# A change to a kernel

A Trainium2 kernel in raw Bass. Each change is traced through the code before it is run; then its result is given, and at the end why.

## The inputs

The reference program's inputs, by name, type and shape:

~~~text
L0_attn_x: float32 [4, 512, 128]
L0_attn_w_qkv: float32 [384, 128]
L0_attn_b_qkv: float32 [384]
L0_attn_w_out: float32 [128, 128]
L0_attn_b_out: float32 [128]
L0_ffn_Wg: float32 [128, 8]
L0_ffn_W1: float32 [8, 128, 256]
L0_ffn_b1: float32 [8, 256]
L0_ffn_W2: float32 [8, 256, 128]
L0_ffn_b2: float32 [8, 128]
L0_c: float32 [4, 128]
L0_wmod: float32 [128, 768]
L1_attn_Wq: float32 [128, 128]
L1_attn_Wk: float32 [128, 128]
L1_attn_Wv: float32 [128, 128]
L1_attn_Wo: float32 [128, 128]
L1_attn_bo: float32 [128]
L1_attn_betas: float32 [1, 4, 1, 1]
L1_attn_mem: float32 [4, 32, 32]
L1_attn_z: float32 [4, 32, 1]
L1_ffn_Wqkv: float32 [6, 128, 3072]
L1_ffn_q_scale: float32 [6, 64]
L1_ffn_k_scale: float32 [6, 64]
L1_ffn_Wo: float32 [6, 1024, 128]
L1_ffn_ln_g: float32 [6, 128]
L1_ffn_ln_b: float32 [6, 128]
L1_ffn_W1: float32 [6, 128, 682]
L1_ffn_b1: float32 [6, 682]
L1_ffn_W2: float32 [6, 341, 128]
L1_ffn_b2: float32 [6, 128]
L1_c: float32 [4, 128]
L1_wmod: float32 [128, 768]
~~~

## The kernel

This version passes the check below. Parts that the changes do not touch are left out, as marked.

~~~python
import math
from contextlib import ExitStack
import numpy as np
import concourse.bass as bass
from concourse import mybir
F32 = mybir.dt.float32
F32R = mybir.dt.float32r
BF16 = mybir.dt.bfloat16
ALU = mybir.AluOpType
ACT = mybir.ActivationFunctionType
AX = mybir.AxisListType
P = 128
B = 4
S = 512
# ... lines 15 to 20 left out
DEPTH, HL, DL, WIN = 6, 16, 64, 32
INNER = HL * DL
PAIRS = HL // 2
DI = int(P * 4 * 2 / 3)
CH = [(0, P), (P, P), (2 * P, DI - 2 * P)]
FFC = len(CH)
# ... lines 27 to 31 left out
def shape_constants():
# ... lines 33 to 44 left out
    half = np.arange(0, DL, 2, dtype=f)
# ... lines 46 to 63 left out
class Chain:
    def __init__(self, eng, sem, base=0):
        self.eng, self.sem, self.base, self.n = eng, sem, base, 0
# ... lines 67 to 69 left out
    def mark(self, ins):
        ins.then_inc(self.sem, 1)
# ... lines 72 to 75 left out
NMAX = 2 * H0 * T
# ... lines 77 to 80 left out
def build(nc, ins, out):
    ctx = ExitStack()
    with ctx:
        def sb(name, shape, dt=F32):
            return ctx.enter_context(nc.sbuf_tensor(name, shape, dt))
        def here():
            return (nc.sbuf_base + 31) // 32 * 32
        def sem(name):
            return ctx.enter_context(nc.semaphore(name))
        ident = sb("ident", [P, P])
        biases_at = here()
# ... lines 92 to 112 left out
        wqkv_at = here()
        QstB = nc.alloc_sbuf_tensor_at("QstB", [P, G, S], F32R, offset=wqkv_at)
        KstB = nc.alloc_sbuf_tensor_at("KstB", [P, G, S], F32R, offset=wqkv_at + 4 * G * S)
        wqkv = sb("wqkv", [P, 3, INNER])
        w_lo = nc.alloc_sbuf_tensor_at("w_lo", [P, 3, INNER], F32R, offset=wqkv_at)
        w_hi = (sb("wq_hi", [P, INNER], F32R), sb("wk_hi", [P, INNER], F32R),
                nc.alloc_sbuf_tensor_at("wv_hi", [P, INNER], F32R, offset=biases_at))
        assert here() >= wqkv_at + 8 * G * S
# ... lines 121 to 127 stand in the diff
        lcol = sb("lcol", [P, DEPTH, 9])
        rtab = sb("rtab", [P, 4, T, DL])
# ... lines 130 to 138 stand in the diff
        mv = sb("mv", [P, T, 2])
        rstd = sb("rstd", [P, T])
        xs_hi = sb("xs_hi", [P, S], F32R)
        tmp = xcur[:, 1, :]
        slab_at = here()
        slab = sb("slab", [P, (2 * G + 2) * S])
        Qst = nc.alloc_sbuf_tensor_at("Qst", [P, G, S], F32R, offset=slab_at)
# ... lines 146 to 151 stand in the diff
                self.at = 0
            def take(self, *shape, part=P):
                n = int(np.prod(shape))
                v = arena[0:part, self.at:self.at + n]
                self.at += n
                assert self.at <= ARENA, self.at
                if len(shape) == 2:
                    v = v.rearrange("p (a b) -> p a b", b=shape[1])
                if len(shape) == 3:
                    v = v.rearrange("p (a b c) -> p a b c", b=shape[1], c=shape[2])
                return v
# ... lines 163 to 170 left out
        pt_at = a.at
# ... lines 172 to 183 left out
        setup.at = pt_at
# ... lines 185 to 211 left out
        xsF, hB = xcur[:, 0, :], hT[:, 0, :]
# ... lines 213 to 223 left out
        Ex = a.take(HL, 2 * WIN)
        mx = a.take(HL)
        sm = a.take(HL)
# ... lines 227 to 233 stand in the diff
        fin = rb.rearrange("p k n -> p (k n)").rearrange("p (b s) -> p b s", b=B)
        fout = ra.rearrange("p r k n -> p (r k n)")[:, 0:B * S].rearrange("p (b s) -> p b s", b=B)
        pj = ctx.enter_context(nc.psum_tensor("pj", [P, 2, S], F32))
# ... lines 237 to 247 left out
        ld_q, ld_k, ld_v, ld_wo, ld_ff = sem("ld_q"), sem("ld_k"), sem("ld_v"), sem("ld_wo"), sem("ld_ff")
# ... lines 249 to 280 left out
        qk_tr, qk_cp, sc_mm, t_sub, e_exp, ri_ok = (
            sem("qk_tr"), sem("qk_cp"), sem("sc_mm"), sem("t_sub"), sem("e_exp"), sem("ri_ok"))
        e_tr, on_ok, on_tr = sem("e_tr"), sem("on_ok"), sem("on_tr")
# ... lines 284 to 289 stand in the diff
            sem("lnb_in"), sem("lnb_var"), sem("lnb_rstd"), sem("lnb_norm"), sem("lnb_back"), sem("lnb_out"))
        masked, tab_ok = sem("masked"), sem("tab_ok")
        x_fin, f_tr, f_cp = sem("x_fin"), sem("f_tr"), sem("f_cp")
# ... lines 293 to 296 left out
        LNB = (lnb_in, lnb_var, lnb_rstd, lnb_norm, lnb_back, lnb_out, lnb_bn, lnb_ag)
# ... lines 298 to 312 left out
        def wait(eng, s_, v_):
            if v_ > 0:
                eng.wait_ge(s_, v_)
        block = ctx.enter_context(nc.Block())
        N_CONST = []
        NB = DEPTH * B
        NTILE = NB * T
        def LC(m, k, w=P):
            return lcol[0:w, m // B, k:k + 1]
        class Slot:
            def __init__(self, l, b, t):
# ... lines 324 to 327 left out
                self.later = 0 < l < DEPTH
# ... lines 329 to 345 left out
        TA, TZ, MY, MZ = NTILE - 2, NTILE - 1, NB - 2, NB - 1
# ... lines 347 to 351 left out
        def _(sp):
            def load(dst, src, late=0):
                sp.dma_start(dst, src, allow_slow_non_contiguous=True).then_inc((ld_const, ld_mid, ld_late)[late], 16)
                N_CONST.append(late)
            x_v = ins["L0_attn_x"].rearrange("b (t p) k -> b p t k", p=P)
            def load_x(b):
                sp.dma_start(rows(b), x_v[b]).then_inc(ld_x[b], 16)
# ... lines 359 to 368 left out
            sp.wait_ge(zeroed, 1)
            for j in range(2):
                for c in range(3):
                    load(bst[c * GW:(c + 1) * GW, 0, j, :],
                         ins["L0_attn_b_qkv"][j * P:(j + 1) * P].rearrange("(g r) -> r g", g=G), 1)
            load(bv[:, :], ins["L0_attn_b_qkv"][2 * P:3 * P].partition_broadcast(P), 1)
            load(bout[:, 0:1], ins["L0_attn_b_out"].unsqueeze(1), 1)
            load(bout[:, 1:2], ins["L1_attn_bo"].unsqueeze(1), 1)
            load(hm[:, :], ins["hm"], 1)
            load(alibi, ins["alibi"], 1)
            for b in range(1, B):
                load_x(b)
            load(wg[:, :], ins["L0_ffn_Wg"], 2)
            load(mw1, ins["L0_ffn_W1"].rearrange("e k h -> k e h"), 2)
            load(mw2, ins["L0_ffn_W2"].rearrange("e (c k) n -> k e c n", c=2), 2)
            for c in range(2):
                load(mb1[:, :, c], ins["L0_ffn_b1"][:, c * P:(c + 1) * P].rearrange("e k -> k e"), 2)
            load(mb2[:, :], ins["L0_ffn_b2"], 2)
            load(rev[:, :, :], ins["rev"], 2)
            load(causal, ins["causal"], 2)
            sp.wait_ge(zeroed, 3)
            for h in range(H1):
                load(memz[h * D1:(h + 1) * D1, h * D1:(h + 1) * D1], ins["L1_attn_mem"][h], 2)
                load(memz[h * D1:(h + 1) * D1, P + h:P + h + 1], ins["L1_attn_z"][h], 2)
            load(wmask[:, :, :], ins["wmask"], 2)
            load(rot[:, :, :, :], ins["rot"], 2)
            load(qks[:, 0, 0:DEPTH, :], ins["L1_ffn_q_scale"].partition_broadcast(P), 2)
            load(qks[:, 1, 0:DEPTH, :], ins["L1_ffn_k_scale"].partition_broadcast(P), 2)
            for k, n in enumerate(("L1_ffn_ln_g", "L1_ffn_ln_b", "L1_ffn_b2")):
                load(lcol[:, :, k], ins[n].rearrange("l k -> k l"), 2)
            for k, (o, n) in enumerate(CH):
                for part_ in range(2):
                    load(lcol[0:n, :, 3 + 3 * part_ + k],
                         ins["L1_ffn_b1"][:, part_ * DI + o:part_ * DI + o + n].rearrange("l k -> k l"), 2)
            w_v = ins["L1_ffn_Wo"].rearrange("l (p k) n -> l k p n", k=P)
            def qkv_weights(l, k):
                wait(sp, pj_mm, (l * (T * B) - 1) * 6 + 2 + 2 * k)
                sp.dma_start(wqkv[:, k, :],
                             ins["L1_ffn_Wqkv"][l:l + 1, :, k * INNER:(k + 1) * INNER]
                             .rearrange("a k n -> (a k) n")).then_inc(LD_W[k], 16)
            def wo_weights(l):
# ... lines 410 to 419 stand in the diff
                                 ).then_inc(ld_ff, 16)
            def windows(g, t):
                sp.wait_ge(v_cp, g * 2 + 2)
                wait(sp, o_mm, g - 1)
                for u in range(2):
                    f = slice(u * S, (u + 1) * S)
                    for w in range(1, G):
                        sp.dma_start(V2[u * DL:(u + 1) * DL, t % 2, w, :],
                                     Vt[(w - 1) * WIN:(w + 1) * WIN, t, f]).then_inc(v2_in[t % 2], 16)
                    sp.dma_start(V2[u * DL + WIN:(u + 1) * DL, t % 2, 0, :], Vt[0:WIN, t, f]
                                 ).then_inc(v2_in[t % 2], 16)
                    if t > 0:
                        sp.dma_start(V2[u * DL:u * DL + WIN, t % 2, 0, :], Vt[P - WIN:P, t - 1, f]
                                     ).then_inc(v2_in[t % 2], 16)
            def slot(s_):
                l, b, t, g = s_.l, s_.b, s_.t, s_.g
                if s_.later and b == 0 and t == 0:
                    qkv_weights(l, 2)
                layer_end = s_.ahead is not None and b == B - 1 and t == T - 1
                if layer_end:
                    qkv_weights(l + 1, 0)
                if s_.later and b == 0 and t == 2:
# ... lines 442 to 447 stand in the diff
                    ff_weights(l)
            def gate_spread(b):
                sp.wait_ge(s_ev, b + 1)
                sp.dma_start(gate_mem[b], sT[0:NE, :]).then_inc(gate_out, 16)
                if b == 0:
                    sp.wait_ge(pv_done, B * H0 // 4)
                if b >= 2:
                    sp.wait_ge(m_sc, (b - 1) * NE)
                sp.wait_ge(gate_out, b * 16 + 16)
                for n in range(TURNED, NE):
                    sp.dma_start(gate_rows[:, b % 2, n - TURNED, :], gate_mem[b, n].partition_broadcast(P)
# ... lines 459 to 461 left out
            sp.wait_ge(scores, B * H0 * T + 3 * H1 * T)
            for k in range(3):
                sp.dma_start(wqkv[:, k, :], ins["L1_ffn_Wqkv"][0, :, k * INNER:(k + 1) * INNER]
# ... lines 465 to 470 stand in the diff
            windows(TZ, T - 1)
            out_v = out.rearrange("b (t p) k -> b p t k", p=P)
            for b in range(B):
                sp.wait_ge(f_cp, b + 1)
                sp.dma_start(out_v[b], fout[:, b, :].rearrange("p (t k) -> p t k", k=P)).then_inc(st_out, 16)
            sp.wait_ge(st_out, 16 * B)
# ... lines 477 to 482 left out
        def _(pe):
            def mm(o, l, r, start=True, stop=True, **k):
                return nc.tensor.matmul(o, l, r, start=start, stop=stop, **k)
# ... lines 486 to 521 left out
            def stack(k, b, i, bank):
                mm(bank, wst[:, k, i % 2, i // 2, :], H(b)).then_inc(st_mm, 1)
# ... lines 524 to 535 left out
            def mem_query(b, bank):
                mm(bank, wT[:, 4, :], H(b)).then_inc(qk_mm, 1)
# ... lines 538 to 551 left out
            def out_project(k, b, bank):
                pe.wait_ge(of_ev, k * B + b + 1)
                mm(bank, wT[:, 4 * k + 3, :], OS[b % 2]).then_inc(prj, 1)
# ... lines 555 to 622 left out
            def first_layer(h):
# ... lines 624 to 626 left out
                if b < B - 1:
# ... lines 628 to 639 left out
                    for f, i in enumerate(FILL.get(r, ())):
                        if f == 0:
                            pe.wait_ge(st_lo, made(0, b + 1) + i)
                        else:
                            wait(pe, o_tok, h // 4 - 1)
# ... lines 645 to 670 left out
            def up(j):
                b, n = divmod(j, NE)
                for c in range(2):
                    if j >= 1:
                        pe.wait_ge(m_relu, j * 2 - 1 + c)
                    mm(pj[:, c], mw1[:, n, c * P:(c + 1) * P], H(b)).then_inc(m_h, 1)
# ... lines 677 to 834 left out
            def project(g, t, c):
                if c < 2:
                    wait(pe, v_cp, g * 2 - 1 + c)
# ... lines 838 to 843 left out
                mm(pj[:, c % 2], xs_lo[:, x_], w_hi[k][:, w_], start=False).then_inc(pj_mm, 1)
# ... lines 845 to 868 left out
            def window_scores(g, t, i):
# ... lines 870 to 872 left out
                for pr in range(4 * i, 4 * i + 4):
                    for u in range(2):
                        d = slice(u * DL, (u + 1) * DL)
                        for w in range(G):
                            last = mm(sc[w * WIN:(w + 1) * WIN, u, pr * 2 * WIN:(pr + 1) * 2 * WIN],
# ... lines 878 to 882 left out
            def values(n, g, t, i):
# ... lines 884 to 886 left out
                wait(pe, on_ok, g)
                for pr in range(4 * i, 4 * i + 4):
                    for u in range(2):
                        d = slice(u * DL, (u + 1) * DL)
                        for w in range(G):
                            q = slice(w * WIN, (w + 1) * WIN)
                            last = mm(oo[q, u, pr * DL:(pr + 1) * DL], PT[d, pr, q],
                                      V2[d, t % 2, w, pr * DL:(pr + 1) * DL], skip_group_check=True)
# ... lines 895 to 903 stand in the diff
                n2, t2 = (n, t - 2) if t >= 2 else (n - 1, t + 2)
                weighted_ = min(g - 2, NTILE)
# ... lines 906 to 929 left out
                def values_(i):
                    if i == 0 and s_.mw is not None:
                        pe.wait_ge(y_att, s_.mw * T + s_.iw + 1)
                    if i == 0 and t == 0 and m2 is not None:
                        pe.wait_ge(lnb_out, m2 + 1)
                    if i == 0 and t >= 1 and m2 is not None:
                        pe.wait_ge(ff_ev, m2 * FFC + t)
# ... lines 937 to 943 left out
                def wo_quarter(m, i):
                    pe.wait_ge(o_cp, (m * T + i + 1) * 2)
                    tok = slice(i * P, (i + 1) * P)
                    for p_ in range(PAIRS):
                        last = mm(oo[:, 1, tok], wo[:, p_, :], oT[:, p_, tok], start=(p_ == 0),
                                  stop=(p_ == PAIRS - 1))
# ... lines 950 to 955 stand in the diff
                    last.then_inc(w2_mm, 1)
                if b == 0 and t == 0:
                    pe.wait_ge(wl_ok[0], l + 1)
                queries(0)
                if s_.mw is not None:
                    if b == 0 and t == 3:
                        pe.wait_ge(ld_wo, l * 16 + 16)
                    if t >= 1 and m2 is not None:
                        pe.wait_ge(gelu_ev, m2 * FFC + t)
                    wait(pe, on_ok, g - 2)
                    wo_quarter(s_.mw, s_.iw)
                if t == 3 and m1 is not None:
                    pe.wait_ge(t_sub, g - 1)
                    pe.wait_ge(xs_f, m1 + 1)
# ... lines 970 to 975 left out
                if t == 3 and m2 is not None:
                    ff_down(m2)
# ... lines 978 to 1000 left out
                    window_scores(g - 1, (t - 1) % T, 0)
                if d_:
# ... lines 1003 to 1009 stand in the diff
                    pe.wait_ge(on_ok, g - 1)
                    norm_back(LNB, LNB_BANKS[1], m1)
# ... lines 1012 to 1021 left out
            def last_out_project(lo, hi):
                tok = slice(lo * P, hi * P)
                for p_ in range(PAIRS):
                    last = mm(oo[:, 0 if lo == 1 else 1, tok], wo[:, p_, :], oT[:, p_, tok], start=(p_ == 0),
                              stop=(p_ == PAIRS - 1))
                last.then_inc(wo_mm, 1)
            def last_down(m):
                for k, (o, w) in enumerate(CH):
                    pe.wait_ge(ff_ev, m * FFC + k + 1)
                    last = mm(LAST_DOWN[m], w2[0:w, k, :], fa[0:w, k, :], start=(k == 0), stop=(k == FFC - 1))
# ... lines 1032 to 1038 stand in the diff
                    pe.wait_ge(qk_cp, TZ * 4 + j + 1)
                    turn_probs(TA, j)
                values(NB - 1, TA, T - 2, 0)
# ... lines 1042 to 1058 left out
                ff_up(MY, 1, LAST_FF[MY][1])
# ... lines 1060 to 1064 left out
                pe.wait_ge(ff_ev, MY * FFC + 1)
                ff_up(MY, 2, LAST_FF[MY][2])
                pe.wait_ge(xs_f, MZ + 1)
# ... lines 1068 to 1074 stand in the diff
                last_down(MZ)
                final(B - 1)
            run_slots(slot)
            drain()
        @block.vector
        def _(ve):
            v = nc.vector
            def ln_stats(sems, bank, k, entered):
                if entered is not None:
# ... lines 1084 to 1091 left out
            def ln_apply(sems, bank, k):
                ve.wait_ge(sems[2], k + 1)
                for t in range(T):
                    last = v.tensor_scalar(xn[:, t, :], bank[:, t * P:(t + 1) * P], mv[:, t, 0:1],
                                           rstd[:, t:t + 1], ALU.subtract, ALU.mult)
# ... lines 1097 to 1117 left out
            v.tensor_tensor(cw[:, 2], cw[:, 0], cT[:, :, :], ALU.mult).then_inc(silu_d, 1)
# ... lines 1119 to 1157 left out
            def low(k, b, i, bank):
# ... lines 1159 to 1162 left out
                v.scalar_tensor_tensor(out=dst, in0=bank[q], scalar=bst[q, k, j, g_:g_ + 1],
                                       in1=dst, op0=ALU.add, op1=ALU.subtract).then_inc(st_lo, 1)
# ... lines 1165 to 1182 left out
            def elu_sum(b):
                ve.wait_ge(elu_e, b + 1)
                v.scalar_tensor_tensor(out=sqT, in0=qTs, scalar=0.0, in1=eq_, op0=ALU.max,
                                       op1=ALU.add).then_inc(elu_s, 1)
# ... lines 1187 to 1202 left out
            def mix(b):
# ... lines 1204 to 1210 left out
                v.tensor_tensor(o_, o_, AM(b), ALU.add).then_inc(mixed, 1)
            def add_out(k, b, bank):
# ... lines 1213 to 1216 left out
                v.tensor_tensor(X(b), X(b), tmp[:, :], ALU.add).then_inc(x_add, 1)
# ... lines 1218 to 1233 left out
            def heads(k, h0, h1, first, each):
                nh, hb, sbs, gb = places(k)
                bias = (alibi, causal)[k]
# ... lines 1237 to 1299 left out
            def route_in(b, bank):
# ... lines 1301 to 1303 left out
                v.tensor_tensor(R[0], lg, wide(0), ALU.subtract).then_inc(lg_sub, 1)
# ... lines 1305 to 1322 left out
            def route_out(b):
# ... lines 1324 to 1327 left out
                v.tensor_tensor(R[11 + b % 2], R[10], wide(5), ALU.mult).then_inc(routed, 1)
            def add_experts(b):
                ve.wait_ge(m_y, (b + 1) * NE)
                ch.do(v.tensor_scalar(tmp[:, :], oo[:, 0], modT[:, b, GB:GB + 1], None, ALU.mult))
                v.tensor_tensor(X(b), X(b), tmp[:, :], ALU.add).then_inc(x_add, 1)
            def experts():
                for j in range(NE * B):
# ... lines 1335 to 1350 left out
                    v.tensor_tensor(hsc[:, j % 2], hes[:, j % 2], gate.unsqueeze(1).broadcast_to([P, 2, S]),
                                    ALU.mult).then_inc(m_sc, 1)
# ... lines 1353 to 1454 left out
            def rotate(g, t, c):
                k, hf = c // 2, c % 2
                wait(ve, sum_ok, g * 2 + k - 1)
# ... lines 1458 to 1463 left out
                v.tensor_tensor(ra[:, t % 2, k, co].rearrange("p (h u d) -> p h u d", u=2, d=DL // 2), src,
                                tc_.unsqueeze(1).broadcast_to(wide), ALU.mult)
                v.tensor_tensor(rb[:, k, co].rearrange("p (h u d) -> p h u d", u=2, d=DL // 2),
                                src[:, :, ::-1, :], ts_.unsqueeze(1).broadcast_to(wide), ALU.mult
                                ).then_inc(rot_ev, 1)
            def lengths(g, c):
                k, hf = c // 2, c % 2
                v.tensor_reduce(ss[:, k, hf * PAIRS:(hf + 1) * PAIRS, 0],
                                sq[:, c % 2].rearrange("p (h d) -> p h d", d=DL), AX.X, ALU.add
                                ).then_inc(ss_ok, 1)
            def clamp(g, k):
                ve.wait_ge(ss_ok, g * 4 + 2 * k + 2)
                wait(ve, qk_rdy, g * 2 - 2 + k + 1)
                v.tensor_reduce(rr[:, k, :], ss[:, k, :, :], AX.X, ALU.max).then_inc(r_ok, 1)
            def soft1(g):
# ... lines 1479 to 1482 left out
                v.tensor_tensor(Tm.rearrange("p (a u) b -> p u a b", u=2),
                                sc[:, :, :].rearrange("p u (a b) -> p u a b", b=2 * WIN),
                                mx.rearrange("p (u a) -> p u a", u=2).unsqueeze(3)
                                .broadcast_to([P, 2, PAIRS, 2 * WIN]), ALU.subtract).then_inc(t_sub, 1)
            def row_sums(g):
                ve.wait_ge(e_exp, g + 1)
                v.tensor_reduce(sm, Ex, AX.X, ALU.add).then_inc(sm_ok, 1)
# ... lines 1490 to 1492 left out
            def weighted(g):
                ve.wait_ge(ri_ok, g + 1)
                wait(ve, on_tr, g * 2)
                ve.wait_ge(o_mm, g + 1)
                v.tensor_tensor(On.rearrange("p (a u d) -> p u a d", u=2, d=DL),
                                oo[:, :, :].rearrange("p u (a d) -> p u a d", d=DL),
                                ri.rearrange("p (a u) -> p u a", u=2).unsqueeze(3)
                                .broadcast_to([P, 2, PAIRS, DL]), ALU.mult).then_inc(on_ok, 1)
            def weights_low(l, k):
                ve.wait_ge(wh_ok[k], l + 1)
                v.tensor_tensor(w_lo[:, k, :], wqkv[:, k, :], w_hi[k][:, :], ALU.subtract).then_inc(wl_ok[k], 1)
            def ff_gate(m, k, bank):
# ... lines 1505 to 1511 stand in the diff
                def add_attention():
                    part = YT[:, s_.yw:s_.yw + P]
                    ve.wait_ge(wo_mm, s_.mw * T + s_.iw + 1)
                    v.tensor_tensor(part, oo[:, 1, s_.iw * P:(s_.iw + 1) * P], part, ALU.add).then_inc(y_att, 1)
                if b == 0 and t == 0:
                    ve.wait_ge(tab_ok, l * 2 + 1)
                wait(ve, qk_tr, (g - 2) * 4 + 2)
                if t >= 1 and m2 is not None:
                    ff_gate(m2, t - 1, oo)
                rotate(g, t, 0)
                if t == 3 and m1 is not None:
                    ln_stats(LNB, LNB_BANKS[0], m1, m1)
                if s_.mw is not None:
# ... lines 1525 to 1535 left out
                if t == 3 and m1 is not None:
                    ln_apply(LNB, LNB_BANKS[0], m1)
                if t == 3 and m2 is not None:
                    y = YT[:, s_.y2:s_.y2 + S]
                    ve.wait_ge(w2_mm, m2 + 1)
                    v.scalar_tensor_tensor(out=y, in0=sc[:, 0], scalar=LC(m2, 2), in1=y,
                                           op0=ALU.add, op1=ALU.add).then_inc(y_ff, 1)
                if b == 0 and t == 0:
                    ve.wait_ge(tab_ok, l * 2 + 2)
                wait(ve, qk_tr, (g - 2) * 4 + 4)
# ... lines 1546 to 1563 left out
            def final_sum(b):
# ... lines 1565 to 1567 left out
                v.scalar_tensor_tensor(out=fin[:, b, :], in0=YT[:, b * S:(b + 1) * S],
                                       scalar=modT[:, b, 6 + GB:7 + GB], in1=XT[:, b * S:(b + 1) * S],
                                       op0=ALU.mult, op1=ALU.add).then_inc(x_fin, 1)
# ... lines 1571 to 1573 left out
            def last_attention(lo, hi):
                b = (B - 1) * S
                part = YT[:, b + lo * P:b + hi * P]
                ve.wait_ge(wo_mm, MZ * T + lo + 1)
                v.tensor_tensor(part, oo[:, 0 if lo == 1 else 1, lo * P:hi * P], part, ALU.add).then_inc(y_att, 1)
            def last_sum(m):
                b = m % B * S
                ve.wait_ge(w2_mm, m + 1)
                v.scalar_tensor_tensor(out=YT[:, b:b + S], in0=LAST_DOWN[m], scalar=LC(m, 2),
                                       in1=YT[:, b:b + S], op0=ALU.add, op1=ALU.add).then_inc(y_ff, 1)
# ... lines 1584 to 1613 left out
        def _(ac):
            def act(o, i, f, **k):
                return nc.scalar.activation(o, i, f, **k)
# ... lines 1617 to 1623 left out
            def ln_finish(sems, bank, k, scale, bias, dst):
                ac.wait_ge(sems[4], k + 1)
                act(dst, bank, ACT.Identity, scale=scale, bias=bias).then_inc(sems[5], 1)
# ... lines 1627 to 1639 left out
            def mem_query(b, bank):
                ac.wait_ge(qk_mm, b + 1)
                act(qTs, bank, ACT.Copy).then_inc(qk_ev, 1)
# ... lines 1643 to 1645 left out
            def out_copy(k, b, bank):
                ac.wait_ge(of_tr, k * B + b + 1)
                act(OS[b % 2], bank, ACT.Copy).then_inc(of_ev, 1)
            def group_out(k, g):
# ... lines 1650 to 1653 left out
                act(OTs, oo[:, 0], ACT.Copy).then_inc(o_copied, 1)
            def heads(k, h0, h1, each):
                nh, hb, sbs, gb = places(k)
                for h in range(h0, h1 + 1):
                    for i in range(T):
# ... lines 1659 to 1670 left out
                        if h < h1:
# ... lines 1672 to 1675 left out
                            act(Pr[:, n % 4, 0:w], Ssb[:, n % 4, 0:w], ACT.Exp, scale=-1.0,
                                bias=nmax[:, n % NMAX:n % NMAX + 1], **kept).then_inc(probs, 1)
# ... lines 1678 to 1769 left out
            def weights_high(l, k):
                ac.wait_ge(LD_W[k], l * 16 + 16)
                act(w_hi[k][:, :], wqkv[:, k, :], ACT.Copy).then_inc(wh_ok[k], 1)
# ... lines 1773 to 1780 left out
            def table(g, l, k):
                ac.wait_ge(tabs, l + 1)
                wait(ac, rot_ev, g * 4 - 2 + 2 * k)
                act(rtab[:, 2 * k:2 * k + 2], rnext[:, 2 * k:2 * k + 2], ACT.Copy).then_inc(tab_ok, 1)
# ... lines 1785 to 1787 left out
            def copy_v(g, t, c):
                ac.wait_ge(pj_mm, g * 6 + c + 5)
                act(Vt[:, t, :].rearrange("p (u a d) -> p a u d", u=2, d=DL)[:, 4 * c:4 * c + 4],
                    pj[:, c].rearrange("p (a u d) -> p a u d", u=2, d=DL), ACT.Copy).then_inc(v_cp, 1)
# ... lines 1792 to 1796 left out
            def take_qk_part(g, t, j):
                ac.wait_ge(qk_tr, g * 4 + j + 1)
                src = tr[:, j % 2].rearrange("p (a b) -> p a b", b=DL)
                at = j % 2 * DL
                dst = qT[:, :, at:at + DL] if j < 2 else kT[:, :, WIN + t * P + at:WIN + t * P + at + DL]
                act(dst, src, ACT.Copy).then_inc(qk_cp, 1)
            def mask(g, t):
                wait(ac, t_sub, g)
                act(sc[:, :, :].rearrange("p u (a b) -> p (u a) b", b=2 * WIN),
                    wmask[:, 1 if t == 0 else 0, :].unsqueeze(1).broadcast_to([P, HL, 2 * WIN]), ACT.Copy
                    ).then_inc(masked, 1)
            def take_probs(g, j):
                ac.wait_ge(e_tr, g * 2 + j + 1)
                if j == 0:
                    wait(ac, o_mm, g)
                act(PT[:, 4 * j:4 * j + 4, :], tr[:, j].rearrange("p (a b) -> p a b", b=P), ACT.Copy
                    ).then_inc(pt_cp, 1)
            def take_out(g, t, j):
# ... lines 1815 to 1824 stand in the diff
                g2, t2 = g - 2, (t - 2) % T
                layer_end = s_.ahead is not None and b == B - 1 and t == T - 1
                wait(ac, ss_ok, g * 4 - 1)
# ... lines 1828 to 1830 left out
                if s_.later and b == 0 and t == 0:
                    weights_high(l, 1)
                    table(g, l, 1)
                if d_:
                    ac.wait_ge(t_sub, g - 1)
                    wait(ac, e_tr, g2 * 2)
                    wait(ac, sm_ok, g2)
# ... lines 1838 to 1840 left out
                wait(ac, ss_ok, g * 4)
# ... lines 1842 to 1850 left out
                if s_.later and b == 0 and t == 0:
# ... lines 1852 to 1860 left out
                if c_ and t == 3:
                    if m2 is not None:
                        ac.wait_ge(y_ff, m2 + 2)
                    if m1 is not None:
                        ac.wait_ge(lnb_norm, m1 + 1)
# ... lines 1866 to 1872 left out
                if s_.ahead is not None and t == 1:
# ... lines 1874 to 1876 left out
                    shifted(xs_hi, YT[:, s_.ahead:s_.ahead + S], 0, P).then_inc(xs_h, 1)
                if t == 2 and m1 is not None:
                    ac.wait_ge(y_att, m1 * T + T)
# ... lines 1880 to 1885 stand in the diff
                wait(ac, o_mm, g - T + 2)
                copy_v(g, t, 0)
                if t < 3 and m2 is not None:
                    function_tables(GELU_SET)
                if d_:
                    wait(ac, wo_mm, (g2 // T - 1) * T + t2 + 1)
                    take_out(g2, t2, 0)
                    take_out(g2, t2, 1)
                if t < 3 and m2 is not None:
                    gelu(m2, t, oo)
# ... lines 1896 to 1901 stand in the diff
                    take_qk_part(g, t, 0)
                    take_qk_part(g, t, 1)
            def drain():
# ... lines 1905 to 1916 left out
                ac.wait_ge(wo_mm, MY * T + T)
# ... lines 1918 to 1922 left out
                gelu(MY, 0, LAST_FF[MY][0])
                gelu(MY, 1, LAST_FF[MY][1])
                for j in range(2):
                    take_out(TZ, T - 1, j)
                ac.wait_ge(y_att, MZ * T + 3)
# ... lines 1928 to 1934 stand in the diff
        @block.gpsimd
        def _(gp):
            p_ = nc.gpsimd
            ch = Chain(gp, pool_c)
            p_.memset(bst[:, :, :, :], 0.0).then_inc(zeroed, 1)
            p_.memset(memz[:, :], 0.0).then_inc(zeroed, 1)
            p_.memset(lcol[:, :, :], 0.0).then_inc(zeroed, 1)
            ch.do(p_.memset(half_neg[:, :], -0.5))
            def power(sems, k):
                gp.wait_ge(sems[7], k + 1)
                p_.tensor_scalar(rstd[:, :], mv[:, :, 1], 1.0, EPS, ALU.mult, ALU.add).then_inc(sems[1], 1)
                gp.wait_ge(sems[1], k + 1)
                p_.tensor_tensor(rstd[:, :], rstd[:, :], half_neg[:, 0:T], ALU.pow).then_inc(sems[2], 1)
            def mask_heads():
                for h in range(B * H0):
# ... lines 1950 to 1955 left out
                    gp.wait_ge(st_lo, made(0, b) + 2 * g_ + 1)
                    if h >= 2:
                        gp.wait_ge(scores, (h - 1) * T)
                    p_.tensor_scalar(Qm[:, h % 2, :], QS[b % 2][:, g_, :], hm[:, hl % (H0 // G):hl % (H0 // G) + 1],
                                     1.0, ALU.mult, ALU.mult).then_inc(q_masked, 1)
            power(LNA, 0)
            gp.wait_ge(ld_mid, n_mid)
            mask_heads()
            for area in (xs_hi[:, 0:1].bitcast(F32), xs_lo[:, 0:1].bitcast(F32), xsF[:, 0:1],
                         qks[:, :, DEPTH, :]):
                p_.memset(area, 0.0).then_inc(zeroed, 1)
            for i in range(NORM_AT["B", B - 1], len(NORMS) - 2):
                power(LNA, i)
            gp.wait_ge(scores, B * (H0 + H1) * T)
            p_.memset(V2, 0.0).then_inc(zeroed, 1)
            def add_parts(g, t, k):
                gp.wait_ge(rot_ev, g * 4 + 2 * k + 2)
                r_ = ra[:, t % 2, k, :]
                p_.tensor_tensor(r_, r_, rb[:, k, :], ALU.add).then_inc(sum_ok, 1)
            def newton(g, k):
                gp.wait_ge(pow_ok, g * 2 + k + 1)
                p_.tensor_tensor(rl[:, k, :], rs[:, k, :], rs[:, k, :], ALU.mult).then_inc(newt, 1)
                gp.wait_ge(newt, g * 8 + 4 * k + 1)
                p_.tensor_tensor(rl[:, k, :], rl[:, k, :], rr[:, k, :], ALU.mult).then_inc(newt, 1)
                gp.wait_ge(newt, g * 8 + 4 * k + 2)
                p_.tensor_scalar(rl[:, k, :], rl[:, k, :], -0.5, 1.5, ALU.mult, ALU.add).then_inc(newt, 1)
                gp.wait_ge(newt, g * 8 + 4 * k + 3)
                p_.tensor_tensor(rs[:, k, :], rs[:, k, :], rl[:, k, :], ALU.mult).then_inc(newt, 1)
            def scaled(g, t, k):
                gp.wait_ge(sum_ok, g * 2 + k + 1)
                gp.wait_ge(newt, g * 8 + 4 * k + 4)
                r3 = ra[:, t % 2, k, :].rearrange("p (h d) -> p h d", d=DL)
                p_.tensor_tensor(r3, r3, rs[:, k, :].unsqueeze(2).broadcast_to([P, HL, DL]), ALU.mult
                                 ).then_inc(qk_rdy, 1)
            def low_half(k, y, lo, hi):
                gp.wait_ge(xs_h, k)
                hp = P // 2
                p_.tensor_tensor(xs_lo[0:hp, lo:hi], y[0:hp, lo:hi], xs_hi[0:hp, lo:hi], ALU.subtract
                                 ).then_inc(xs_m, 1)
                gp.wait_ge(xs_m, k)
                a_ = max(lo, 1)
                p_.tensor_tensor(xs_lo[hp:P, a_:hi], y[hp:P, a_ - 1:hi - 1], xs_hi[hp:P, a_:hi], ALU.subtract
                                 ).then_inc(xs_l, 1)
                gp.wait_ge(xs_l, k)
# ... lines 2000 to 2005 stand in the diff
                    qv = qks[:, k, l:l + 1, :]
                    p_.tensor_tensor(rnext[:, 2 * k], rot[:, 2 * k], qv.broadcast_to([P, T, DL]), ALU.mult)
                    for u in range(2):
                        h_ = slice(u * DL // 2, (u + 1) * DL // 2)
                        o_ = slice((1 - u) * DL // 2, (2 - u) * DL // 2)
                        last = p_.tensor_tensor(rnext[:, 2 * k + 1, :, h_], rot[:, 2 * k + 1, :, h_],
                                                qks[:, k, l:l + 1, o_].broadcast_to([P, T, DL // 2]), ALU.mult)
                last.then_inc(tabs, 1)
            def slot(s_):
                l, b, t, n, g = s_.l, s_.b, s_.t, s_.n, s_.g
                if t == 3 and s_.m1 is not None:
                    power(LNB, s_.m1)
# ... lines 2018 to 2023 stand in the diff
                if t == 0:
                    low_half(n * 2 + 2, YT[:, s_.y0:s_.y0 + S], P, S)
                if s_.ahead is not None and t == 1:
# ... lines 2027 to 2029 left out
                if s_.ahead is not None and b == B - 1 and t == T - 1:
                    weights_low(l + 1, 0)
# ... lines 2032 to 2037 stand in the diff
                    weights_low(l + 1, 1)
            weights_low(0, 0)
            weights_low(0, 1)
            gp.wait_ge(wl_ok[0], 1)
            low_half(1, YT[:, 0:S], 0, P)
            gp.wait_ge(pv_done, B // 2 * 10)
            p_.memset(kT[:, :, 0:WIN], 0.0).then_inc(zeroed, 1)
            p_.memset(ss[:, :, :, 1], 1e-24).then_inc(zeroed, 1)
# ... lines 2046 to 2052 stand in the diff
        'L1_ffn_Wqkv', 'L1_ffn_q_scale', 'L1_ffn_k_scale', 'L1_ffn_Wo', 'L1_ffn_ln_g', 'L1_ffn_ln_b',
        'L1_ffn_W1', 'L1_ffn_b1', 'L1_ffn_W2', 'L1_ffn_b2', 'L1_c', 'L1_wmod']
def kernel(**inputs):
# ... lines 2056 to 2067 left out
~~~

## The check

Each version is built for the chip and then run in the instruction-level simulator with its race detector on. The run must end, and the outputs must be finite and agree with the reference within bounds. A version can fail by a data race, a semaphore race, a deadlock, NaN or inf, wrong values, a read of memory that it has not written, or a refusal by the build. The simulator fills memory that was never written with NaN and refuses most reads of bytes that still belong to an earlier tile.

## Change 1, to the kernel above

~~~diff
--- before.py
+++ after.py
@@ -121,7 +121,9 @@
         wo_at = here()
         VhB = nc.alloc_sbuf_tensor_at("VhB", [P, T, H0, PADH], F32, offset=wo_at)
         wo = sb("wo", [P, PAIRS, P])
+        w1_at = here()
         w1 = sb("w1", [P, 2 * DI])
+        w1_lo = nc.alloc_sbuf_tensor_at("w1_lo", [P, 2 * DI], F32R, offset=w1_at)
         w2 = sb("w2", [P, FFC, P])
         assert here() >= wo_at + 4 * T * H0 * PADH
         qks = sb("qks", [P, 2, DEPTH + 1, DL])
@@ -130,9 +132,12 @@
         rnext = wT[:, :, :].rearrange("p (k a) (b d) -> p k (a b) d", k=4, b=2)
         XT = sb("XT", [P, B * S])
         YT = sb("YT", [P, B * S])
+        xcur_at = here()
         xcur = sb("xcur", [P, 2, S])
+        hB_hi = nc.alloc_sbuf_tensor_at("hB_hi", [P, S], F32R, offset=xcur_at + 4 * S)
         hT_at = here()
         hT = sb("hT", [P, 2, S])
+        hB_lo = nc.alloc_sbuf_tensor_at("hB_lo", [P, S], F32R, offset=hT_at)
         xs_lo = nc.alloc_sbuf_tensor_at("xs_lo", [P, S], F32R, offset=hT_at + 4 * S)
         xn = sb("xn", [P, T, P])
         stats = sb("stats", [P, T, 6])
@@ -146,6 +151,7 @@
         Kst = nc.alloc_sbuf_tensor_at("Kst", [P, G, S], F32R, offset=slab_at + 4 * G * S)
         Qm = nc.alloc_sbuf_tensor_at("Qm", [P, 2, S], F32R, offset=slab_at + 8 * G * S)
         ARENA = 27504
+        arena_at = here()
         arena = sb("arena", [P, ARENA])
         class Area:
             def __init__(self):
@@ -227,7 +233,9 @@
         ri = a.take(HL)
         PT = a.take(PAIRS, P)
         oT = a.take(PAIRS, S)
-        ge = a.take(FFC, S)
+        ge = a.take(2, S)
+        w1_hi = nc.alloc_sbuf_tensor_at("w1_hi", [P, 2 * DI], F32R, offset=arena_at + 4 * a.at)
+        a.take(2 * DI)
         fa = a.take(FFC, S)
         V2 = slab[:, 0:G * INNER].rearrange("p (b w f) -> p b w f", b=2, w=G)
         On = slab[:, G * INNER:(G + 1) * INNER]
@@ -284,6 +292,7 @@
         v2_in = (sem("v2_even"), sem("v2_odd"))
         pt_cp, o_mm, o_cp, wo_mm, y_att, xs_f = (
             sem("pt_cp"), sem("o_mm"), sem("o_cp"), sem("wo_mm"), sem("y_att"), sem("xs_f"))
+        ld_w1, w1_h, w1_l, hb_h, hb_l = sem("ld_w1"), sem("w1_h"), sem("w1_l"), sem("hb_h"), sem("hb_l")
         w1_mm, gelu_ev, ff_ev, w2_mm, y_ff = (
             sem("w1_mm"), sem("gelu_ev"), sem("ff_ev"), sem("w2_mm"), sem("y_ff"))
         lnb_in, lnb_var, lnb_rstd, lnb_norm, lnb_back, lnb_out = (
@@ -410,10 +419,12 @@
                 wait(sp, wo_mm, l * (T * B))
                 sp.dma_start(wo[:, :, :], w_v[l:l + 1].rearrange("a k p n -> (a k) p n")
                              ).then_inc(ld_wo, 16)
+            def up_weights(l):
+                wait(sp, w1_mm, l * B * FFC)
+                sp.dma_start(w1[:, :], ins["L1_ffn_W1"][l:l + 1].rearrange("a k n -> (a k) n")
+                             ).then_inc(ld_w1, 16)
             def ff_weights(l):
                 wait(sp, w2_mm, l * B)
-                sp.dma_start(w1[:, :], ins["L1_ffn_W1"][l:l + 1].rearrange("a k n -> (a k) n")
-                             ).then_inc(ld_ff, 16)
                 for k, (o, n) in enumerate(CH):
                     sp.dma_start(w2[0:n, k, :],
                                  ins["L1_ffn_W2"][l:l + 1, o:o + n, :].rearrange("a k n -> (a k) n")
@@ -442,6 +453,8 @@
                     wo_weights(l)
                 if layer_end:
                     qkv_weights(l + 1, 1)
+                if s_.later and b == 1 and t == 3:
+                    up_weights(l)
                 if s_.c_:
                     windows(g - 1, (t - 1) % T)
                 if s_.later and b == 1 and t == 3:
@@ -465,6 +478,7 @@
                              ).then_inc(LD_W[k], 16)
             sp.wait_ge(pv_done, B // 2 * 10)
             wo_weights(0)
+            up_weights(0)
             ff_weights(0)
             sp.wait_ge(zeroed, 8)
             run_slots(slot)
@@ -895,9 +909,14 @@
                 if i == 1:
                     last.then_inc(o_mm, 1)
             def ff_up(m, k, bank):
-                o, w = CH[k]
-                mm(bank[0:w, 1], w1[:, DI + o:DI + o + w], hB)
-                mm(bank[0:w, 0], w1[:, o:o + w], hB).then_inc(w1_mm, 1)
+                w = CH[k][1]
+                for half, o in ((1, DI + CH[k][0]), (0, CH[k][0])):
+                    mm(bank[0:w, half], w1_hi[:, o:o + w], hB_hi[:, :], stop=False)
+                    mm(bank[0:w, half], w1_lo[:, o:o + w], hB_hi[:, :], start=False, stop=False)
+                    if half:
+                        pe.wait_ge(hb_l, m + 1)
+                    last = mm(bank[0:w, half], w1_hi[:, o:o + w], hB_lo[:, :], start=False)
+                last.then_inc(w1_mm, 1)
             def slot(s_):
                 l, b, t, n, g = s_.l, s_.b, s_.t, s_.n, s_.g
                 new, c_, d_, m1, m2 = s_.new, s_.c_, s_.d_, s_.m1, s_.m2
@@ -950,6 +969,8 @@
                     last.then_inc(wo_mm, 1)
                 def ff_down(m):
                     pe.wait_ge(ff_ev, m * FFC + 3)
+                    if b == 2:
+                        pe.wait_ge(ld_ff, s_.l2 * 48 + 48)
                     pe.wait_ge(t_sub, g - 1)
                     for k, (o, w) in enumerate(CH):
                         last = mm(sc[:, 0], w2[0:w, k, :], fa[0:w, k, :], start=(k == 0), stop=(k == FFC - 1))
@@ -1003,7 +1024,9 @@
                     out_()
                 if t < 3 and m2 is not None:
                     if b == 2 and t == 0:
-                        pe.wait_ge(ld_ff, s_.l2 * 64 + 64)
+                        pe.wait_ge(w1_l, s_.l2 + 1)
+                    if t == 0:
+                        pe.wait_ge(hb_h, m2 + 1)
                     pe.wait_ge(on_ok, g - 1)
                     ff_up(m2, t, oo)
                 if t == 3 and m1 is not None:
@@ -1032,7 +1055,7 @@
                 last.then_inc(w2_mm, 1)
             def drain():
                 pe.wait_ge(v_cp, TZ * 2 + 2)
-                pe.wait_ge(lnb_out, MY + 1)
+                pe.wait_ge(hb_h, MY + 1)
                 ff_up(MY, 0, LAST_FF[MY][0])
                 pe.wait_ge(e_exp, TA + 1)
                 for j in range(2):
@@ -1068,7 +1091,7 @@
                 norm_in(LNB, LAST_NORM[0], xsF)
                 last_down(MY)
                 norm_back(LNB, LAST_NORM[1], MZ)
-                pe.wait_ge(lnb_out, MZ + 1)
+                pe.wait_ge(hb_h, MZ + 1)
                 for k in range(FFC):
                     ff_up(MZ, k, LAST_FF[MZ][k])
                 final(2)
@@ -1505,7 +1528,7 @@
                 w = CH[k][1]
                 ve.wait_ge(gelu_ev, m * FFC + k + 1)
                 v.scalar_tensor_tensor(out=fa[0:w, k, :], in0=bank[0:w, 0], scalar=LC(m, 3 + k, w),
-                                       in1=ge[0:w, k, :], op0=ALU.add, op1=ALU.mult).then_inc(ff_ev, 1)
+                                       in1=ge[0:w, k % 2, :], op0=ALU.add, op1=ALU.mult).then_inc(ff_ev, 1)
             def slot(s_):
                 l, b, t, n, g = s_.l, s_.b, s_.t, s_.n, s_.g
                 new, c_, d_, m1, m2 = s_.new, s_.c_, s_.d_, s_.m1, s_.m2
@@ -1815,10 +1838,16 @@
                 ac.wait_ge(on_tr, g * 2 + j + 1)
                 act(oT[:, :, t * P + j * DL:t * P + (j + 1) * DL], tr[:, j].rearrange("p (a b) -> p a b", b=DL),
                     ACT.Copy).then_inc(o_cp, 1)
+            def up_high(l):
+                ac.wait_ge(ld_w1, l * 16 + 16)
+                act(w1_hi[:, :], w1[:, :], ACT.Copy).then_inc(w1_h, 1)
+            def hidden_high(m):
+                ac.wait_ge(lnb_out, m + 1)
+                act(hB_hi[:, :], hB, ACT.Copy).then_inc(hb_h, 1)
             def gelu(m, k, bank):
                 w = CH[k][1]
                 ac.wait_ge(w1_mm, m * FFC + k + 1)
-                act(ge[0:w, k, :], bank[0:w, 1], ACT.Gelu, bias=LC(m, 6 + k, w)).then_inc(gelu_ev, 1)
+                act(ge[0:w, k % 2, :], bank[0:w, 1], ACT.Gelu, bias=LC(m, 6 + k, w)).then_inc(gelu_ev, 1)
             def slot(s_):
                 l, b, t, n, g = s_.l, s_.b, s_.t, s_.n, s_.g
                 new, c_, d_, m1, m2 = s_.new, s_.c_, s_.d_, s_.m1, s_.m2
@@ -1880,6 +1909,8 @@
                     shifted(xsF, YT[:, s_.y1:s_.y1 + S], 0, S).then_inc(xs_f, 1)
                 if layer_end:
                     weights_high(l + 1, 0)
+                if b == 1 and t == 3:
+                    up_high(l)
                 if t == 0:
                     wait(ac, pj_mm, n * (6 * T))
                     shifted(xs_hi, YT[:, s_.y0:s_.y0 + S], P, S).then_inc(xs_h, 1)
@@ -1896,6 +1927,7 @@
                     function_tables(LOG_EXP)
                 if t == 3 and m1 is not None:
                     ln_finish(LNB, LNB_BANKS[1], m1, LC(m1, 0), LC(m1, 1), hB)
+                    hidden_high(m1)
                 if t == T - 1:
                     inverse_root(g, 1)
                 if c_:
@@ -1928,7 +1960,10 @@
                 shifted(xsF, YT[:, (B - 1) * S:B * S], 0, S).then_inc(xs_f, 1)
                 gelu(MY, 2, LAST_FF[MY][2])
                 ln_finish(LNB, LAST_NORM[1], MZ, LC(MZ, 0), LC(MZ, 1), hB)
+                hidden_high(MZ)
                 for k in range(FFC):
+                    if k == 2:
+                        ac.wait_ge(ff_ev, MZ * FFC + 1)
                     gelu(MZ, k, LAST_FF[MZ][k])
             run_slots(slot)
             drain()
@@ -2000,6 +2035,12 @@
             def weights_low(l, k):
                 gp.wait_ge(wh_ok[k], l + 1)
                 p_.tensor_tensor(w_lo[:, k, :], wqkv[:, k, :], w_hi[k][:, :], ALU.subtract).then_inc(wl_ok[k], 1)
+            def up_low(l):
+                gp.wait_ge(w1_h, l + 1)
+                p_.tensor_tensor(w1_lo[:, :], w1[:, :], w1_hi[:, :], ALU.subtract).then_inc(w1_l, 1)
+            def hidden_low(m):
+                gp.wait_ge(hb_h, m + 1)
+                p_.tensor_tensor(hB_lo[:, :], hB, hB_hi[:, :], ALU.subtract).then_inc(hb_l, 1)
             def tables(l):
                 wait(gp, tab_ok, l * 2)
                 for k in range(2):
@@ -2018,6 +2059,8 @@
                 if g > 0:
                     newton(g - 1, 1)
                     scaled(g - 1, (t - 1) % T, 1)
+                if t == 0 and s_.m2 is not None:
+                    hidden_low(s_.m2)
                 add_parts(g, t, 0)
                 newton(g, 0)
                 scaled(g, t, 0)
@@ -2032,6 +2075,8 @@
                 if g == 1:
                     power(LNA, NORM_AT["D", 3])
                 add_parts(g, t, 1)
+                if b == 1 and t == 3:
+                    up_low(l)
                 if g == 0:
                     power(LNA, NORM_AT["D", 2])
                 if s_.ahead is not None and b == B - 1 and t == T - 1:
@@ -2046,7 +2091,9 @@
             run_slots(slot)
             newton(TZ, 1)
             scaled(TZ, T - 1, 1)
+            hidden_low(MY)
             power(LNB, MZ)
+            hidden_low(MZ)
 _INS = ['L0_attn_x', 'L0_attn_w_qkv', 'L0_attn_b_qkv', 'L0_attn_w_out', 'L0_attn_b_out', 'L0_ffn_Wg',
         'L0_ffn_W1', 'L0_ffn_b1', 'L0_ffn_W2', 'L0_ffn_b2', 'L0_c', 'L0_wmod', 'L1_attn_Wq', 'L1_attn_Wk',
         'L1_attn_Wv', 'L1_attn_Wo', 'L1_attn_bo', 'L1_attn_betas', 'L1_attn_mem', 'L1_attn_z',
~~~

### Trace

1. Hunks in order.
- SBUF aliases: `w1_lo` on `w1`, `hB_hi` on `xcur[:,1]` (`tmp`), `hB_lo` on `hT[:,0]` (`hB`).
- Arena: `ge` 3 to 2 slots; `w1_hi` takes 2*DI = 682 words.
- Semaphores `ld_w1, w1_h, w1_l, hb_h, hb_l`.
- SP: `up_weights` split off `ff_weights`; called after `pv_done` and at b==1, t==3.
- PE: `ff_up` becomes three F32R products per half; `ff_down` waits `ld_ff` at 48 per layer; `ff_up` waits `w1_l`, `hb_h`; two drain waits change.
- VE: `ge[k % 2]`.
- ACT: `up_high`, `hidden_high`, gelu into `k % 2`, a drain wait at k == 2.
- Pool: `up_low`, `hidden_low`, and their calls.

2. Sizes. DI = 341 and CH = (0,128), (128,128), (256,85). `ge` shrinks 1536 to 1024 words, and `w1_hi` adds 682, so the area grows 170 words. `a.take` asserts against 27504. Several takes are left out, so the total cannot be formed. `sb("arena", [P, ARENA])` is unchanged, so SBUF as a whole does not grow. The addresses `xcur_at + 4 * S` = `xcur[:,1]` and `arena_at + 4 * a.at` match the tensors allocated next.

3. Operands. Is `w1_hi[:, 597:682]` legal as a stationary F32R operand? Its start, 597*4 bytes, is a multiple of 4, which is what the Trainium skill's SBUF page on operand start alignment asks. It reads 128 partitions; the output is `bank[0:85, half]`, 512 fp32, one bank. The skill does not say that F32R weights need an even count. Pool touches only SBUF in both new ops. The in-place F32R write over an F32 source has the form of `weights_low`.

4. Accumulation. For half 1: start with `stop=False`, then `start=False, stop=False`, then `start=False` with stop true. Half 0 follows, in the other bank. Groups do not interleave in a bank. `last` is the half-0 final product, so `w1_mm` still rises once per `ff_up`. Matmuls complete in program order, so that increment covers half 1 too.

5. Slot arithmetic. The drain handles MY = NB-2 and MZ = NB-1 after slot n = NB-1, so at slot n m1 = n-1 and m2 = n-2. At b==2, m2 = 4l and `l2` = l. At b==1, m2 = 4l-1, the old layer's last.

6. `w1` reload. `wait(sp, w1_mm, l * B * FFC)` for l=1 needs 12. `ff_up(3,2)` runs at b==1, t==2 and makes the count 12. SP waits at b==1, t==3, before `windows(g - 1, ...)`. Could PE need a later SP transfer to reach 12? ACT's `gelu(m2, 2)` in slot t==2 already needs that same count, and the windows used by PE there belong to earlier tiles. SP is not in a cycle. For l=5 the count is 60, reached the same way. For l=0 there is no wait beyond `pv_done`, which still precedes the load over `VhB`.

7. `w1_hi` and `w1_lo`. ACT waits `ld_w1` at l*16+16; the DMA itself followed `w1_mm`, so the old `w1_hi` reads are over. Pool waits `w1_h` l+1, overwrites `w1` in place and increments `w1_l`. PE waits `w1_l` at `s_.l2 + 1` at b==2, t==0. Values are 1 for l=0 and 6 for l=5. Each new wait has one producer per layer.

8. Cycle at b==1, t==3? ACT waits `lnb_norm, m1 + 1` earlier in the slot; Pool's `power(LNB, s_.m1)` stands at the start of its slot, before `up_low`. Pool's `add_parts(g, t, 0)` and `add_parts(g, t, 1)` also precede `up_low`. ACT's `inverse_root(g, 1)` comes after `up_high` but is only consumed by `newton(g - 1, 1)` in Pool's next slot. The order is acyclic on the printed lines.

9. `hB` chain, m=0. `ln_finish` writes `hB` at n=1, t==3. `hidden_high` has `ac.wait_ge(lnb_out, m + 1)`, closing the same-engine read-after-write. `hidden_low` waits `hb_h`, overwrites `hB`, raises `hb_l`. PE waits `hb_h` 1 before its first product and `hb_l` 1 before reading `hB_lo`. For chunks 1 and 2 the waits are already met. The next `ln_finish`, at n=2, t==3, follows `gelu(m2, 2)`, which waited `w1_mm` 3. PE itself had waited `hb_l`, so both Pool's access and PE's reads are over.

10. Does Pool block too soon at t==0? `hidden_low` follows `newton(g - 1, 1)` and `scaled(g - 1, ...)`, so the previous tile's keys are delivered first. What it waits for is ACT's work in slot g-1. Nothing in that work needs `add_parts(g, t, 0)`.

11. `hB_hi` over `tmp`. The printed users are `add_out` and `add_experts`, both VE work, finished with an `x_add`. The first `hidden_high` is at g=7, while the last `LNA` norms seen in slots are at g=0 and g=1. VE's `lnb_norm` of slot 7 precedes ACT's write. Users of `tmp` in left-out lines cannot be judged.

12. `ge` with two slots. Does chunk 2 overwrite chunk 0 before VE reads it? PE at t==2 has `pe.wait_ge(ff_ev, m2 * FFC + t)` = 3m2+2 in `values_(0)`, ahead of `ff_up(m2, 2)`; gelu waits `w1_mm` for that. `ff_gate(m2, 0)` is done. Next batch's chunk 0 against old chunk 2: `ff_down` waits `ff_ev` m*3+3 before the later `ff_up`.

13. Drain. `pe.wait_ge(ff_ev, MY * FFC + 1)` precedes `ff_up(MY, 2)`, protecting slot 0. `last_down(MY)` waits `ff_ev` up to 3MY+3 before `ff_up(MZ, 0)`. For MZ, PE issues all three with no such wait, and the new `ac.wait_ge(ff_ev, MZ * FFC + 1)` at k == 2 protects slot 0. VE needs only `gelu_ev` of chunk 0 for that gate, so there is no printed loop. Pool issues `hidden_low(MY)`, `power(LNB, MZ)`, `hidden_low(MZ)`: PE needs `hb_l` MY+1 first, then the MZ statistics, then `hb_l` MZ+1. That agrees with PE's order. `ln_finish` for MZ comes after `gelu(MY, 2)`.

14. `ld_ff`. Three DMAs per layer give 48. The first use of a layer's `w2` is `ff_down(4l)` at b==2, t==3, which waits l2*48+48. The next layer's loads wait `w2_mm` l*B, behind that wait, so the full 48 are consumed before more arrive.

15. Numbers. The sum hi*hi + lo*hi + hi*lo drops only lo*lo, as `project` does. `ACT.Copy` and the subtraction write every element read, on all 128 partitions, so no NaN remains.

16. Weighing. No fault was found. The riskiest new access is `gelu` of chunk 2 into the slot of chunk 0, closed by the `ff_ev` waits in step 12 and the added drain wait. Remaining doubt rests on the unseen arena total, unseen users of `tmp`, and builder rules for an 85-column F32R weight at an odd element offset. The forecast is that the version should pass.

Verdict before the run: it passes the check (chance of passing: 80 in 100).

### Result

The version passed the check. It also gave the right result on a Trainium2 chip.

## Why change 1 passed

A near version deadlocked:

~~~text
DeadlockException: Deadlock detected!
simulate(): machine quiescent with 23 timeline(s) still parked — deadlock:
  core 0 I-1346: parked on SemWait { wait: SyncWait { sync_type: semaphore, id: 231, ant_name: Some("f_cp"), wait_mode: sem_ge_imm, wait_value: Some(1), wait_reg: None }, receive_overhead_ns: 0 }
  core 0 I-28753: parked on SemWait { wait: SyncWait { sync_type: semaphore, id: 215, ant_name: Some("hb_l"), wait_mode: sem_ge_imm, wait_value: Some(23), wait_reg: None }, receive_overhead_ns: 29 }
[cut]
~~~

From that version to this one:

~~~diff
--- before.py
+++ after.py
@@ -2092,4 +2092,5 @@
             newton(TZ, 1)
             scaled(TZ, T - 1, 1)
+            hidden_low(MY)
             power(LNB, MZ)
             hidden_low(MZ)
~~~

Semaphore order at the tail decides the case, and the rule comes from the code. NB is 24, so MY = 22 and MZ = 23. `slot` calls `hidden_low(s_.m2)` only at t == 0. The last slot batch is n = 23, and with m2 = n - 2 (its definition is not printed) it reaches 21, leaving `hb_l` at 22. PE's `ff_up(MY, 0, LAST_FF[MY][0])` then runs `pe.wait_ge(hb_l, m + 1)`, which needs 23.

Only `hidden_low(MY)` in Pool's tail supplies that count, ahead of `power(LNB, MZ)`. The near version lacks this line. Its Pool reaches `power(LNB, MZ)` first and waits on `sems[7]`, the `lnb_ag` count for MZ. Those statistics need PE's `norm_in(LNB, LAST_NORM[0], xsF)`, which stands after the `ff_up(MY, ...)` calls.

The message shows `I-28753` parked on `hb_l` with `wait_value: Some(23)`, which fits this PE wait. `I-1346`, parked on `f_cp` at 1, is likely the first output store, a consequence. The Pool entry is likely among those cut. The passing order gives PE 23, then the MZ statistics, then `hidden_low(MZ)` raises `hb_l` to 24.

The trace in hindsight. The forecast was right. Step 13 decided it: it sets `hidden_low(MY)`, `power(LNB, MZ)`, `hidden_low(MZ)` against PE's order, "PE needs `hb_l` MY+1 first", which is the count 23 in the near version's message. It did not say what leaving out `hidden_low(MY)` would do.



Step 5's m1 and m2 come from left-out lines. Step 12 relies on unseen calls of `values_`; the printed `pe.wait_ge(on_ok, g - 1)` before `ff_up` supports that order. Step 11 leaves unseen users of `tmp` open. The builder accepted the arena total and the 85-column F32R operand at column 597, and the chip run gave right results with it. The race detector reported nothing on `tmp` in this run.

To carry over. When a change adds a semaphore handoff inside a software-pipelined slot loop, count the increments the loop gives and place the missing tail calls on the producing engine in the consumer's drain order, each ahead of any wait that needs that consumer to be past the wait that the call serves.
